# A change to a kernel

A Trainium2 kernel in raw Bass. Each change is traced through the code before it is run; then its result is given, and at the end why.

## The inputs

From the reference program:

~~~python
kernel_name = 'mk_sandwich_d1_jaxref_r8_128839'
_drawn_inputs = setup_inputs
def setup_inputs(seed: int=0):
    np.random.seed(seed)
    _w = jnp.asarray
    def _L0_attn_setup():
        import jax, jax.numpy as jnp
        import numpy as np
        INFTY_APPROX = 1e+30
        ROTARY_BASE = 10000.0
        ATTN_SCALE = 1.0 / 128.0
        def rope(x):
            T, D = (x.shape[-2], x.shape[-1])
            half = D // 2
            pos = jnp.arange(T, dtype=jnp.float32)[:, None]
            freqs = jnp.power(ROTARY_BASE, -jnp.arange(half, dtype=jnp.float32) / half)[None, :]
            rad = pos * freqs
            cos = jnp.cos(rad).astype(x.dtype)
            sin = jnp.sin(rad).astype(x.dtype)
            even, odd = jnp.split(x, 2, axis=-1)
            r_even = even * cos - odd * sin
            r_odd = even * sin + odd * cos
            return jnp.concatenate([r_even, r_odd], axis=-1)
        key = jax.random.key(seed)
        ks = jax.random.split(key, 5)
        B, T, M, H, D = (2, 256, 256, 16, 128)
        stddev = M ** (-0.5)
        return {'x': jax.random.normal(ks[0], (B, T, M), dtype=jnp.float32), 'wq': stddev * jax.random.normal(ks[1], (M, H, D), dtype=jnp.float32), 'wk': stddev * jax.random.normal(ks[2], (M, H, D), dtype=jnp.float32), 'wv': stddev * jax.random.normal(ks[3], (M, H, D), dtype=jnp.float32), 'wo': stddev * jax.random.normal(ks[4], (H, D, M), dtype=jnp.float32)}
    _L0_attn_in = _L0_attn_setup()
    def _L0_ffn_setup():
        import jax, jax.numpy as jnp
        import numpy as np
        ALPHA = 1.702
        LIMIT = 7.0
        TOP_K = 4
        B, S, H = (1, 128, 256)
        E, D = (16, 256)
        key = jax.random.key(seed)
        ks = jax.random.split(key, 7)
        s = 0.02
        return {'hidden_states': jax.random.normal(ks[0], (B, S, H), dtype=jnp.float32), 'router_weight': jax.random.normal(ks[1], (E, H), dtype=jnp.float32) * s, 'router_bias': jax.random.normal(ks[2], (E,), dtype=jnp.float32) * s, 'gate_up_proj': jax.random.normal(ks[3], (E, H, 2 * D), dtype=jnp.float32) * s, 'gate_up_proj_bias': jax.random.normal(ks[4], (E, 2 * D), dtype=jnp.float32) * s, 'down_proj': jax.random.normal(ks[5], (E, D, H), dtype=jnp.float32) * s, 'down_proj_bias': jax.random.normal(ks[6], (E, H), dtype=jnp.float32) * s}
    _L0_ffn_in = _L0_ffn_setup()
    _d = {'L0_attn_x': _L0_attn_in['x'], 'L0_attn_wq': _L0_attn_in['wq'], 'L0_attn_wk': _L0_attn_in['wk'], 'L0_attn_wv': _L0_attn_in['wv'], 'L0_attn_wo': _L0_attn_in['wo'], 'L0_ffn_router_weight': _L0_ffn_in['router_weight'], 'L0_ffn_router_bias': _L0_ffn_in['router_bias'], 'L0_ffn_gate_up_proj': _L0_ffn_in['gate_up_proj'], 'L0_ffn_gate_up_proj_bias': _L0_ffn_in['gate_up_proj_bias'], 'L0_ffn_down_proj': _L0_ffn_in['down_proj'], 'L0_ffn_down_proj_bias': _L0_ffn_in['down_proj_bias']}
    _x0 = _d['L0_attn_x']
    _d['L0_attn_x'] = jax.random.normal(jax.random.fold_in(jax.random.key(seed), 1), (4, 256, 256), dtype=_x0.dtype)
    del _x0
    return _d
def setup_inputs(seed=0):
    import zlib
    import numpy as np
    out = dict(_drawn_inputs(seed))
    spreads = {}
    factors = {}
    for name, (base, spread) in spreads.items():
        noise = np.random.default_rng([zlib.crc32(name.encode()), seed]).standard_normal(out[name].shape)
        drawn = base * np.exp(spread * noise) if base else spread * noise
        out[name] = jnp.asarray(drawn.astype(out[name].dtype))
    for name, factor in factors.items():
        out[name] = (out[name] * factor).astype(out[name].dtype)
    return out
~~~

## The kernel

This version passes the check below. Parts that the changes do not touch are left out, as marked.

~~~python
from contextlib import ExitStack
import numpy as np
import concourse.bass as bass
from concourse import mybir
F32 = mybir.dt.float32
F32R = mybir.dt.float32r
I32 = mybir.dt.int32
U32 = mybir.dt.uint32
ALU = mybir.AluOpType
ACT = mybir.ActivationFunctionType
AX_X = mybir.AxisListType.X
P = 128
B, T, M = 4, 256, 256
H, D = 16, 128
E, DF, TOP = 16, 256, 4
N = B * T
KM = M // P
TILES = N // P
SLOTS = B * H
LEAD = 4
QR = 3
RAW = 3
EPS = 1e-5
# ... lines 24 to 29 stand in the diff
BLANK = E * REGION
XG, XT, AR, YR, SUMS = 9, 2, 3, 5, 3
# ... lines 32 to 34 left out
def block_kernel(nc, x_d, wq_d, wk_d, wv_d, wo_d, rw_d, rb_d, gu_d, gub_d, dn_d, dnb_d,
                 rope_cos_d, rope_sin_d, mask_d, ident_d, out_d):
    ctx = ExitStack()
    with ctx:
        def sb(name, shape, dt=F32):
            return ctx.enter_context(nc.sbuf_tensor(name, shape, dt))
        def sem(name):
            return ctx.enter_context(nc.semaphore(name))
        scopes = [ExitStack()]
        def part(name, shape, dt=F32):
            return scopes[-1].enter_context(nc.sbuf_tensor(name, shape, dt))
        x = sb("x", [P, TILES, M])
        xrow = sb("xrow", [P, TILES, ROW])
        xn = xrow[:, :, 0:M]
        ident = sb("ident", [P, P])
# ... lines 50 to 64 left out
        before = sb("before", [P, P])
        ones = sb("ones", [P, P])
        first_slot = sb("first_slot", [P, E])
        tile_edge = sb("tile_edge", [P, 8])
        up_to = sb("up_to", [P, E, E])
# ... lines 70 to 75 stand in the diff
        wv_h = part("wv_h", [P, H // 2, KM, 2 * D], F32R)
        wv_l = part("wv_l", [P, H // 2, KM, 2 * D], F32R)
        scopes.pop().close()
# ... lines 79 to 102 stand in the diff
        raw_o = [part(f"raw_o{a}", [P, M]) for a in range(2)]
        scopes.pop().close()
        xT = part("xT", [P, KM, T])
# ... lines 106 to 113 left out
        wrec = part("wrec", [P, TILES])
        slots = part("slots", [P, 2, E])
        top_slots = part("top_slots", [P, 2, 8])
# ... lines 117 to 131 stand in the diff
        gate = sb("gate", [P, 2, 2, P])
        glu = sb("glu", [P, 2, 2, P])
# ... lines 134 to 139 left out
        rows_d = nc.dram_tensor("rows_d", (BLANK + P, ROW), F32).ap()
        sum_d = [nc.dram_tensor(f"sum{i}_d", (N + P, M), F32).ap() for i in range(SUMS)]
        bank = [ctx.enter_context(nc.psum_tensor(f"bank{i}", [P, 512], F32)) for i in range(8)]
        ps_qk = bank[0:2]
# ... lines 144 to 156 stand in the diff
        dma_x = [sem(f"dma_x{u}") for u in range(4)]
        dma_ident = sem("dma_ident")
# ... lines 159 to 169 left out
        dma_xg = [sem(f"dma_xg{i}") for i in range(XG)]
        dma_sum = [sem(f"dma_sum{i}") for i in range(SUMS)]
# ... lines 172 to 176 left out
        pool_sin = sem("pool_sin")
# ... lines 178 to 181 left out
        pool_table = sem("pool_table")
# ... lines 183 to 196 left out
        act_start = sem("act_start")
# ... lines 198 to 201 left out
        dve_stat = sem("dve_stat")
# ... lines 203 to 206 left out
        dve_rope = sem("dve_rope")
        dve_max = sem("dve_max")
# ... lines 209 to 211 left out
        dve_taken = sem("dve_taken")
# ... lines 213 to 216 left out
        dve_chosen = sem("dve_chosen")
        dve_shifted = sem("dve_shifted")
        dve_earlier = sem("dve_earlier")
        dve_blank = sem("dve_blank")
        dve_route = sem("dve_route")
# ... lines 222 to 227 stand in the diff
        dve_act = sem("dve_act")
        dve_out = sem("dve_out")
# ... lines 230 to 232 left out
        pe_s = sem("pe_s")
        pe_pT = sem("pe_pT")
        pe_oT = sem("pe_oT")
        pe_v = sem("pe_v")
# ... lines 237 to 239 left out
        pe_rank = sem("pe_rank")
        pe_count = sem("pe_count")
# ... lines 242 to 247 stand in the diff
        NORMS = ([("x", u) for u in range(B)] + [n for u in range(B) for n in (("a", u), ("b", u))]
                 + [("moe", u) for u in range(B)])
# ... lines 250 to 265 left out
        def v_split(eng, g):
            if g < DVE_PAIRS:
# ... lines 268 to 273 stand in the diff
            def load_x(u):
                sp.dma_start(x[:, 2 * u:2 * u + 2, :], x_rows[:, 2 * u:2 * u + 2, :]).then_inc(dma_x[u], 16)
            def load_qk(h):
                sp.dma_start(raw_qk[h % RAW][:, 0, :, :], wq_cols[h]).then_inc(dma_qk[h % RAW], 16)
                sp.dma_start(raw_qk[h % RAW][:, 1, :, :], wk_cols[h]).then_inc(dma_qk[h % RAW], 16)
            def load_v(g):
                sp.dma_start(raw_v[:, :, :], wv_cols[g]).then_inc(dma_v, 16)
            def load_o(h):
                sp.dma_start(raw_o[h % 2][:, :], wo_d[h]).then_inc(dma_o[h % 2], 16)
# ... lines 283 to 324 left out
            for h in range(H - 4, H):
                sp.wait_ge(pool_o, h - 1)
# ... lines 327 to 330 left out
            sp.dma_start(sum_rows[0][:, TILES:TILES + 1, :], blank[:, 0:M].unsqueeze(1)).then_inc(dma_blank, 16)
            for later in range(1, SUMS):
                sp.dma_start(sum_rows[later][:, :, :], blank[:, 0:M].unsqueeze(1).broadcast_to([P, TILES + 1, M])).then_inc(dma_blank, 16)
            start_sum(0)
            start_sum(1)
            for j in range(H // 2):
                sp.wait_ge(pe_qk, SLOTS - H + 2 * j + 2)
                load_gu(j)
                load_gu(E // 2 + j)
                sp.wait_ge(pe_v, (SLOTS - H) // 2 + j + 1)
# ... lines 341 to 354 stand in the diff
                sp.dma_start(sum_a[:, 2 * u:2 * u + 2, :], sum_rows[0][:, 2 * u:2 * u + 2, :]).then_inc(dma_result[u], 16)
                sp.dma_start(sum_b[:, 2 * u:2 * u + 2, :], sum_rows[1][:, 2 * u:2 * u + 2, :]).then_inc(dma_result[u], 16)
                sp.dma_start(sum_c[:, 2 * u:2 * u + 2, :], sum_rows[2][:, 2 * u:2 * u + 2, :]).then_inc(dma_result[u], 16)
            for u in range(4):
                sp.wait_ge(dve_out, u + 1)
                sp.dma_start(out_rows[:, 2 * u:2 * u + 2, :], sum_b[:, 2 * u:2 * u + 2, :]).then_inc(dma_out, 16)
            sp.wait_ge(dma_out, 16 * 4)
        @block.gpsimd
        def _(pool):
            pool.memset(minus_half[:, :], -0.5).then_inc(pool_const, 1)
            pool.wait_ge(pool_const, 1)
            def power(kind, u):
                n = NORMS.index((kind, u))
                cols = slice(2 * n, 2 * n + 2)
                pool.wait_ge(dve_var, n + 1)
                pool.tensor_tensor(rstd[:, cols], var_eps[:, cols], minus_half[:, :], ALU.pow).then_inc(pool_rstd, 1)
                pool.wait_ge(pool_rstd, n + 1)
                pool.tensor_tensor(shift[:, cols], minus_mean[:, cols], rstd[:, cols], ALU.mult).then_inc(pool_shift, 1)
# ... lines 373 to 381 left out
            def times_sine(n):
                pool.wait_ge(act_swap, n + 1)
                v = by_sin[:, n % 2, :].rearrange("p (b t) -> p b t", b=2)
                pool.tensor_tensor(v, v, rope_sin[:, :].unsqueeze(1).broadcast_to([P, 2, T]), ALU.mult).then_inc(pool_sin, 1)
            def scatter(t, k):
                pool.indirect_dma_start(out=rows_d, out_offset=bass.IndirectOffsetOnAxis(
                    ap=slot_of[:, t, k:k + 1].bitcast(U32), axis=0), in_=xrow[:, t, :], in_offset=None).then_inc(dma_scatter, 16)
            def may_scatter(r):
                pool.wait_ge(act_norm, B + r + 1)
                pool.wait_ge(dve_route, r + 1)
                pool.wait_ge(dve_slot, r + 1)
            def tables(part):
                if part == 0:
                    pool.memset(xrow[:, :, M:ROW], 0.0).then_inc(pool_table, 1)
                    pool.iota(first_slot[:, :], [[REGION, E]], base=1, channel_multiplier=0,
                              allow_small_or_imprecise_dtypes=True).then_inc(pool_table, 1)
                    pool.iota(tile_edge[:, :], [[P, 8]], base=0, channel_multiplier=0,
# ... lines 399 to 409 stand in the diff
                    pool.memset(tile_edge[:, 0:1], -1.0).then_inc(pool_table, 1)
            power("x", 0)
# ... lines 412 to 424 left out
            pool.iota(blank[:, TOKEN:TOKEN + 1].bitcast(I32), [[0, 1]], base=N, channel_multiplier=1).then_inc(pool_blank, 1)
            for n in range(SLOTS):
# ... lines 427 to 449 left out
                if b == 2:
                    if h == 0:
                        pool.wait_ge(dma_blank, 16 * (E * REGION // P // FILL_STEP + 1 + SUMS))
# ... lines 453 to 459 left out
                if b == 3:
                    if h == 0:
                        scatter(3, 3)
                    if h == 9:
                        may_scatter(2)
# ... lines 465 to 484 stand in the diff
        def _(sc):
            def copy(out, in_):
# ... lines 487 to 493 left out
            def swap(n):
                sc.wait_ge(pe_qk, n + 1)
                if n >= 2:
                    sc.wait_ge(dve_rope, n - 1)
                copy(by_sin[0:64, n % 2, :], ps_qk[n % 2][64:128, :])
                copy(by_sin[64:128, n % 2, :], ps_qk[n % 2][0:64, :]).then_inc(act_swap, 1)
            def softmax_exp(n):
                sc.wait_ge(dve_max, n + 1)
# ... lines 502 to 521 left out
            def normalise(kind, u, out, src, each_tile=None):
                n = NORMS.index((kind, u))
                sc.wait_ge(pool_shift, n + 1)
                for i in range(2):
                    m = sc.activation(out[:, 2 * u + i, :], src[:, 2 * u + i, :], ACT.Identity,
                                      bias=shift[:, 2 * n + i:2 * n + i + 1], scale=rstd[:, 2 * n + i:2 * n + i + 1])
                    if each_tile is not None:
                        m.then_inc(each_tile, 1)
                if each_tile is None:
                    m.then_inc(act_norm, 1)
            def shift_x(u):
                n = NORMS.index(("a", u))
                sc.wait_ge(pool_shift, n + 1)
                for i in range(2):
                    m = sc.activation(x[:, 2 * u + i, :], x[:, 2 * u + i, :], ACT.Identity, bias=shift[:, 2 * n + i:2 * n + i + 1])
                m.then_inc(act_x, 1)
# ... lines 538 to 543 left out
            def moeT_out(r):
                sc.wait_ge(pe_moeT, r + 1)
                if r:
                    sc.wait_ge(pe_logits, r)
                copy(xT[:, :, :], ps_moeT[r][:, :].rearrange("p (k t) -> p k t", k=KM)).then_inc(act_moeT, 1)
            def expo_out(r):
                sc.wait_ge(dve_shifted, r + 1)
                if r:
                    sc.wait_ge(dve_route, r)
                sc.activation(expo[:, :, :], shifted[:, :, :], ACT.Exp).then_inc(act_small, 1)
            def routeT_out(r):
                sc.wait_ge(pe_routeT, r + 1)
                if r:
                    sc.wait_ge(pe_start, r)
                copy(routeT[:, :], ps_routeT[r][0:E, 0:2 * P]).then_inc(act_routeT, 1)
            def start_out(r):
                sc.wait_ge(pe_start, r + 1)
                if r:
                    sc.wait_ge(dma_start, 16 * r)
                copy(started[:, :, :], ps_start[r][:, :].rearrange("p (s m) -> p s m", s=2)).then_inc(act_start, 1)
# ... lines 564 to 584 left out
            for n in range(SLOTS):
# ... lines 586 to 606 left out
                if b >= 1:
                    if h == 3:
                        normalise("b", b - 1, xn, x)
                    if h == 4:
                        if b == 1:
                            qk_split(sc, H - 1)
                            v_split(sc, H // 2 - 1)
                            sc.wait_ge(pool_o, H)
                        moeT_out(b - 1)
                    if h == 6:
                        expo_out(b - 1)
                    if h == 9:
                        routeT_out(b - 1)
# ... lines 620 to 632 stand in the diff
                    sc.wait_ge(pe_gu, i - XT + 1)
                copy(xgT[:, i % XT, :, :], ps_x[i % 2][:, 0:KM * P].rearrange("p (k t) -> p k t", k=KM)).then_inc(act_xgT, 1)
            def gelu(i):
                sc.wait_ge(dve_gate, i + 1)
                if i >= 2:
# ... lines 638 to 644 stand in the diff
                return e
            def weigh(i, e):
                sc.wait_ge(pe_y, i + 1)
                if i >= YR:
# ... lines 649 to 666 stand in the diff
        def _(dve):
            steps = [0]
            def chain(ins):
                steps[0] += 1
                ins.then_inc(dve_stat, 1)
                dve.wait_ge(dve_stat, steps[0])
# ... lines 673 to 722 left out
            def attn_stats(r):
                dve.wait_ge(pe_r, H * (r + 1))
                row_stats(ps_r[r % 2][:, :].rearrange("p (s m) -> p s m", s=2), "a", r, 0)
            def residual(r):
                n = NORMS.index(("a", r))
                dve.wait_ge(pool_rstd, n + 1)
                for i in range(2):
                    m = dve.scalar_tensor_tensor(out=x[:, 2 * r + i, :], in0=ps_r[r % 2][:, i * M:(i + 1) * M],
                                                 scalar=rstd[:, 2 * n + i:2 * n + i + 1], in1=x[:, 2 * r + i, :],
                                                 op0=ALU.mult, op1=ALU.add)
                m.then_inc(dve_taken, 1)
                dve.wait_ge(dve_taken, r + 1)
                row_stats(x, "b", r)
# ... lines 736 to 741 left out
            def choose(r):
# ... lines 743 to 758 left out
                dve.tensor_tensor(shifted[:, :, :], logits[:, tiles, 0:E], best[:, tiles, 0:1].broadcast_to([P, 2, E]),
                                  ALU.subtract).then_inc(dve_shifted, 1)
                dve.tensor_tensor(chosen[:, tiles, :], marked[:, :, 0:E], logits[:, tiles, 0:E], ALU.not_equal).then_inc(dve_chosen, 1)
                dve.wait_ge(dve_chosen, r + 1)
                chain(dve.tensor_tensor(earlier[:, 2 * r + 1, :], earlier[:, 2 * r, :], chosen[:, 2 * r, :], ALU.add))
                dve.tensor_tensor(earlier[:, 2 * r + 2, :], earlier[:, 2 * r + 1, :], chosen[:, 2 * r + 1, :],
                                  ALU.add).then_inc(dve_earlier, 1)
            def share(r):
                tiles = slice(2 * r, 2 * r + 2)
                dve.wait_ge(act_small, r + 1)
# ... lines 769 to 775 stand in the diff
                tiles = slice(2 * r, 2 * r + 2)
                dve.wait_ge(pe_rank, r + 1)
                chain(dve.tensor_tensor(slots[:, :, :], ps_rank[r].rearrange("p (t e) -> p t e", e=E),
                                        first_slot[:, :].unsqueeze(1).broadcast_to([P, 2, E]), ALU.add))
                chain(dve.tensor_tensor(slots[:, :, :], slots[:, :, :], chosen[:, tiles, :], ALU.mult))
                for t in range(2):
# ... lines 782 to 787 stand in the diff
                                  ALU.subtract).then_inc(dve_qk, 1)
            def low_v(g):
                dve.wait_ge(act_wv, g + 1)
                dve.tensor_tensor(wv_l[:, g, :, :], raw_v[:, :, :], wv_h[:, g, :, :].bitcast(F32), ALU.subtract).then_inc(dve_v, 1)
            def high_o(h):
                dve.wait_ge(dma_o[h % 2], 16 * (h // 2) + 16)
                dve.tensor_copy(wo_h[:, h, :], raw_o[h % 2][:, :]).then_inc(dve_wo, 1)
# ... lines 795 to 813 left out
            for n in range(SLOTS):
# ... lines 815 to 837 left out
                if b >= 1:
# ... lines 839 to 842 left out
                    if h == 5:
                        choose(b - 1)
                    if h == 6:
# ... lines 846 to 880 stand in the diff
                                gu_w[:, bass.ds(e, 1), 0, :].rearrange("p o (d s) -> p (o s) d", s=2)).then_inc(dve_gu, 1)
                return e
            def clamp(i, e):
# ... lines 884 to 896 left out
            def gated(i):
                dve.wait_ge(act_glu, i + 1)
                dve.wait_ge(dve_up, i + 1)
                if i >= AR:
# ... lines 901 to 910 stand in the diff
                gated(i)
# ... lines 912 to 917 left out
            for u in range(4):
                dve.wait_ge(dma_result[u], 16 * SUMS)
# ... lines 920 to 927 left out
        def _(pe):
# ... lines 929 to 985 left out
            def output_rows(n):
# ... lines 987 to 1004 left out
            def turn_x(b):
# ... lines 1006 to 1008 left out
                else:
                    pe.wait_ge(dve_slot, b - 1)
                turn_rows(b, ps_spare[b - 1]).then_inc(pe_xT, 1)
            def turn_moe(r):
                pe.wait_ge(act_norm, APPLIED.index(("b", r)) + 1)
                pe.wait_ge(dve_taken, r + 1)
                turn_rows(r, ps_moeT[r]).then_inc(pe_moeT, 1)
            def small_tables():
# ... lines 1017 to 1021 left out
                for k in range(KM):
                    m = pe.transpose(small[:, (4 + k) * E:(5 + k) * E], rw[:, k * P:(k + 1) * P], ident[0:E, 0:E])
                m.then_inc(pe_small, 1)
            def router_logits(r):
# ... lines 1026 to 1032 stand in the diff
                                      start=(k == 0), stop=(k == KM - 1))
# ... lines 1034 to 1049 stand in the diff
                    m = pe.transpose(ps_routeT[r][0:E, s * P:(s + 1) * P], xrow[:, 2 * r + s, M:M + E], ident[:, :])
                m.then_inc(pe_routeT, 1)
            def start_sums(r):
                pe.wait_ge(act_routeT, r + 1)
                for s in range(2):
                    m = pe.matmul(ps_start[r][:, s * M:(s + 1) * M], routeT[:, s * P:(s + 1) * P], dnb[:, :], start=True, stop=True)
                m.then_inc(pe_start, 1)
            def keep_busy(lhs, rhs, count, out=bank[4]):
                for _ in range(count):
                    pe.matmul(out[:, 0:rhs.shape[-1]], lhs, rhs, start=True, stop=True)
# ... lines 1060 to 1072 left out
            for n in range(SLOTS):
# ... lines 1074 to 1088 left out
                if b >= 1:
                    if h == 4:
                        turn_moe(b - 1)
                    if h == 5:
# ... lines 1093 to 1098 stand in the diff
                    if h == 9:
                        turn_route(b - 1)
# ... lines 1101 to 1123 stand in the diff
                    pe.wait_ge(act_xgT, i - 1)
                for k in range(KM):
                    m = pe.transpose(ps_x[i % 2][:, k * P:(k + 1) * P], xg[:, i % XG, k * P:(k + 1) * P], ident[:, :])
                m.then_inc(pe_xgT, 1)
            def gate_up(i):
# ... lines 1129 to 1133 left out
                for s in range(2):
                    for r in range(2):
                        for k in range(KM):
                            m = pe.matmul(ps_gu[i % 2][:, (2 * s + r) * P:(2 * s + r + 1) * P],
                                          gu_now[:, i % 2, k, s, r * P:(r + 1) * P],
# ... lines 1139 to 1145 stand in the diff
                for r in range(2):
                    m = pe.matmul(ps_y[i % 2][:, 0:M], act[:, i % AR, r, :],
# ... lines 1148 to 1163 stand in the diff
def _tables():
    half = D // 2
# ... lines 1166 to 1168 left out
    mask = np.zeros((P, T), np.float32)
# ... lines 1170 to 1189 left out
~~~

## The check

Each version is built for the chip and then run in the instruction-level simulator with its race detector on. The run must end, and the outputs must be finite and agree with the reference within bounds. A version can fail by a data race, a semaphore race, a deadlock, NaN or inf, wrong values, a read of memory that it has not written, or a refusal by the build. The simulator fills memory that was never written with NaN and refuses most reads of bytes that still belong to an earlier tile.

## Change 1, to the kernel above

~~~diff
--- before.py
+++ after.py
@@ -24,6 +24,7 @@
 NEG = -1e30
 ALPHA, LIMIT = 1.702, 7.0
 TILE_MAX = (N * TOP + E * (P - 1)) // P
+EARLY = ((N - T) * TOP - E * (P - 1) + P - 1) // P
 REGION = N
 ROW = M + 32
 TOKEN = M + E
@@ -70,6 +71,22 @@
         tile_no = sb("tile_no", [P, 1])
         earlier = sb("earlier", [P, TILES + 1, E])
         slot_of = sb("slot_of", [P, TILES, TOP], I32)
+        over = sb("over", [P, E, 8])
+        tiles_of = sb("tiles_of", [P, E])
+        below = sb("below", [P, E, E])
+        end_of = sb("end_of", [P, E])
+        passed = sb("passed", [P, E])
+        skip = sb("skip", [P, E])
+        skipped = sb("skipped", [P, E])
+        plan = sb("plan", [P, 4])
+        table = sb("table", [1, 2 * P], I32)
+        early_table = sb("early_table", [1, 2 * P], I32)
+        full_edge = sb("full_edge", [P, 8])
+        full = sb("full", [P, E])
+        before_end = sb("before_end", [P, E])
+        done = sb("done", [P, E])
+        hop = sb("hop", [P, E])
+        base = sb("base", [P, 2])
         scopes.append(ExitStack())
         qk_h = part("qk_h", [P, H, 2, KM, D], F32R)
         qk_l = part("qk_l", [P, H, 2, KM, D], F32R)
@@ -79,24 +96,24 @@
         gu_w = sb("gu_w", [P, E, KM, 2 * DF])
         dn_w = sb("dn_w", [P, E, 2, M])
         scopes.append(ExitStack())
-        wo_h = part("wo_h", [P, H, M], F32R)
-        wo_l = part("wo_l", [P, H, M], F32R)
         xT_h = part("xT_h", [P, 2, KM, T], F32R)
         xT_l = part("xT_l", [P, 2, KM, T], F32R)
         rope_cos = part("rope_cos", [P, T])
         rope_sin = part("rope_sin", [P, T])
-        mask = part("mask", [P, T])
-        V = part("V", [P, 2, 2, 2 * D])
         by_sin = part("by_sin", [P, 2, 2 * T])
         qkT = part("qkT", [P, QR, 2, T])
         score = part("score", [P, 2, P + T])
         row_bias = part("row_bias", [P, 2, 2])
         row_sum = part("row_sum", [P, 2, 2])
         row_rec = part("row_rec", [P, 2, 2])
+        mask = part("mask", [P, T])
         prob = part("prob", [P, 2, P + T])
         probT = part("probT", [P, P + T])
+        V = part("V", [P, 2, 2, 2 * D])
         oT_h = part("oT_h", [P, 2, T], F32R)
         oT_l = part("oT_l", [P, 2, T], F32R)
+        wo_h = part("wo_h", [P, H, M], F32R)
+        wo_l = part("wo_l", [P, H, M], F32R)
         scopes.append(ExitStack())
         raw_qk = [part(f"raw_qk{a}", [P, 2, KM, D]) for a in range(RAW)]
         raw_v = part("raw_v", [P, KM, 2 * D])
@@ -117,15 +134,6 @@
         routeT = part("routeT", [E, 2 * P])
         started = part("started", [P, 2, M])
         scopes.pop().close()
-        over = sb("over", [P, E, 8])
-        tiles_of = sb("tiles_of", [P, E])
-        below = sb("below", [P, E, E])
-        end_of = sb("end_of", [P, E])
-        passed = sb("passed", [P, E])
-        skip = sb("skip", [P, E])
-        skipped = sb("skipped", [P, E])
-        plan = sb("plan", [P, 4])
-        table = sb("table", [1, 2 * P], I32)
         xg = sb("xg", [P, XG, ROW])
         gu_now = sb("gu_now", [P, 2, KM, 2, DF])
         xgT = sb("xgT", [P, XT, KM, P])
@@ -144,13 +152,15 @@
         ps_s, ps_pT, ps_oT, ps_v = bank[2:6]
         ps_r = bank[6:8]
         ps_spare = [bank[6 + (u + 1) % 2] for u in range(B)]
-        ps_logits = [ps_spare[r + 1][:, 0:2 * E] for r in range(B - 1)] + [bank[0][:, 0:2 * E]]
-        ps_rank = [ps_spare[r + 1][:, 2 * E:4 * E] for r in range(B - 1)] + [bank[1][:, 0:2 * E]]
+        ps_logits = [ps_spare[r + 1][:, 0:2 * E] for r in range(B - 1)] + [bank[7][:, 0:2 * E]]
+        ps_rank = [ps_spare[r + 1][:, 2 * E:4 * E] for r in range(B - 1)] + [bank[6][:, 0:2 * E]]
         ps_moeT = ps_spare[1:] + [bank[6]]
-        ps_routeT = ps_spare[1:] + [bank[3]]
-        ps_start = ps_spare[1:] + [bank[5]]
-        ps_count = bank[2][:, 0:E]
-        ps_table = bank[4]
+        ps_routeT = ps_spare[1:] + [bank[7]]
+        ps_start = ps_spare[1:] + [bank[7]]
+        ps_early_count = ps_spare[B - 1][:, 4 * E:5 * E]
+        ps_early_table = ps_spare[B - 1]
+        ps_count = bank[6][:, 2 * E:3 * E]
+        ps_table = bank[6]
         ps_x = bank[0:2]
         ps_gu = bank[2:4]
         ps_y = bank[4:6]
@@ -222,6 +232,8 @@
         dve_slot = sem("dve_slot")
         dve_plan = sem("dve_plan")
         dve_table = sem("dve_table")
+        dve_early_plan = sem("dve_early_plan")
+        dve_early_table = sem("dve_early_table")
         dve_gu = sem("dve_gu")
         dve_gate = sem("dve_gate")
         dve_up = sem("dve_up")
@@ -242,6 +254,8 @@
         pe_routeT = sem("pe_routeT")
         pe_start = sem("pe_start")
         pe_table = sem("pe_table")
+        pe_early_count = sem("pe_early_count")
+        pe_early_table = sem("pe_early_table")
         pe_xgT = sem("pe_xgT")
         pe_gu = sem("pe_gu")
         pe_y = sem("pe_y")
@@ -268,6 +282,9 @@
                 eng.wait_ge(dve_v, g + 1)
             else:
                 eng.wait_ge(pool_v, g + 1 - DVE_PAIRS)
+        def entry(i, column):
+            t, j = (early_table, i) if i < EARLY else (table, i - EARLY)
+            return t[0:1, column * P + j:column * P + j + 1]
         block = ctx.enter_context(nc.Block())
         @block.sync
         def _(sp):
@@ -341,14 +358,24 @@
                 load_dn(j)
                 load_dn(E // 2 + j)
             start_sum(2)
+            def load_rows(i):
+                row = sp.value_load(entry(i, 1), min_val=0, max_val=BLANK)
+                if i >= XG:
+                    sp.wait_ge(dma_sum[(i - XG) % SUMS], 16 * ((i - XG) // SUMS + 1))
+                sp.dma_start(xg[:, i % XG, :], rows_d[bass.ds(row, P), :]).then_inc(dma_xg[i % XG], 16)
+            sp.wait_ge(dve_early_table, 1)
+            sp.wait_ge(dma_scatter, 16 * (TILES - 2) * TOP)
+            sp.wait_ge(pe_v, SLOTS // 2)
+            sp.wait_ge(pool_sin, SLOTS)
+            sp.wait_ge(dve_rope, SLOTS)
+            sp.wait_ge(pe_s, SLOTS)
+            for i in range(EARLY):
+                load_rows(i)
             start_sum(3)
             sp.wait_ge(dve_table, 1)
             sp.wait_ge(dma_scatter, 16 * TILES * TOP)
-            for i in range(TILE_MAX):
-                row = sp.value_load(table[0:1, P + i:P + i + 1], min_val=0, max_val=BLANK)
-                if i >= XG:
-                    sp.wait_ge(dma_sum[(i - XG) % SUMS], 16 * ((i - XG) // SUMS + 1))
-                sp.dma_start(xg[:, i % XG, :], rows_d[bass.ds(row, P), :]).then_inc(dma_xg[i % XG], 16)
+            for i in range(EARLY, TILE_MAX):
+                load_rows(i)
             for i in range(SUMS):
                 sp.wait_ge(dma_sum[i], 16 * ((TILE_MAX - 1 - i) // SUMS + 1))
             for u in range(4):
@@ -399,11 +426,13 @@
                               allow_small_or_imprecise_dtypes=True).then_inc(pool_table, 1)
                     pool.iota(up_to[:, :, :], [[1, E], [-1, E]], base=0, channel_multiplier=0,
                               allow_small_or_imprecise_dtypes=True).then_inc(pool_table, 1)
+                    pool.iota(full_edge[:, :], [[P, 8]], base=P, channel_multiplier=0,
+                              allow_small_or_imprecise_dtypes=True).then_inc(pool_table, 1)
                     pool.iota(tile_no[:, :], [[0, 1]], base=0, channel_multiplier=1,
                               allow_small_or_imprecise_dtypes=True).then_inc(pool_table, 1)
                     pool.memset(ones[:, :], 1.0).then_inc(pool_table, 1)
                 else:
-                    pool.wait_ge(pool_table, 6)
+                    pool.wait_ge(pool_table, 7)
                     pool.iota(xrow[:, :, TOKEN:TOKEN + 1].bitcast(I32), [[P, TILES], [0, 1]], base=0, channel_multiplier=1).then_inc(pool_table, 1)
                     pool.tensor_scalar(before[:, :], mask[:, P:T], 0.0, None, ALU.is_lt).then_inc(pool_table, 1)
                     pool.tensor_scalar(up_to[:, :, :], up_to[:, :, :], 0.0, None, ALU.is_ge).then_inc(pool_table, 1)
@@ -465,20 +494,27 @@
                     if 9 <= h < 13:
                         scatter(4, h - 9)
                         scatter(5, h - 9)
-            power("a", B - 1)
-            power("b", B - 1)
-            may_scatter(B - 1)
-            for t in (6, 7):
-                for k in range(TOP):
-                    scatter(t, k)
-            pool.wait_ge(dma_start, 16 * B)
-            for i in range(TILE_MAX):
+            def add_rows(i):
                 pool.wait_ge(act_y, i + 1)
                 if i >= SUMS:
                     pool.wait_ge(dma_sum[i % SUMS], 16 * (i // SUMS))
                 pool.indirect_dma_start(out=sum_d[i % SUMS], out_offset=bass.IndirectOffsetOnAxis(
                     ap=xg[:, i % XG, TOKEN:TOKEN + 1].bitcast(U32), axis=0), in_=y[:, i % YR, :], in_offset=None,
                     compute_op=ALU.add).then_inc(dma_sum[i % SUMS], 16)
+            power("a", B - 1)
+            power("b", B - 1)
+            pool.wait_ge(dma_start, 16 * (B - 1))
+            for i in range(3):
+                add_rows(i)
+            may_scatter(B - 1)
+            for t in (6, 7):
+                for k in range(TOP):
+                    scatter(t, k)
+            for i in range(3, EARLY):
+                add_rows(i)
+            pool.wait_ge(dma_start, 16 * B)
+            for i in range(EARLY, TILE_MAX):
+                add_rows(i)
             for u in range(4):
                 power("moe", u)
         @block.scalar
@@ -620,13 +656,6 @@
                     if h == 10:
                         start_out(b - 1)
             oT_high(SLOTS - 1)
-            normalise("b", B - 1, xn, x)
-            moeT_out(B - 1)
-            expo_out(B - 1)
-            routeT_out(B - 1)
-            start_out(B - 1)
-            for u in range(B):
-                shift_x(u)
             def xgT_out(i):
                 sc.wait_ge(pe_xgT, i + 1)
                 if i >= XT:
@@ -638,7 +667,7 @@
                     sc.wait_ge(dve_act, i - 1)
                 sc.activation(glu[:, i % 2, :, :], gate[:, i % 2, :, :], ACT.Gelu_apprx_sigmoid).then_inc(act_glu, 1)
             def place_gu(i):
-                e = sc.value_load(table[0:1, i:i + 1], min_val=0, max_val=E - 1)
+                e = sc.value_load(entry(i, 0), min_val=0, max_val=E - 1)
                 if i >= 2:
                     sc.wait_ge(pe_gu, i - 1)
                 copy(gu_now[:, i % 2, 1, :, :], gu_w[:, bass.ds(e, 1), 1, :].rearrange("p o (d s) -> p (o s) d", s=2)).then_inc(act_gu, 1)
@@ -649,18 +678,41 @@
                     sc.wait_ge(dma_sum[(i - YR) % SUMS], 16 * ((i - YR) // SUMS + 1))
                 sc.activation(y[:, i % YR, :], ps_y[i % 2][:, 0:M], ACT.Copy,
                               scale=xg[:, i % XG, bass.ds(e + M, 1)]).then_inc(act_y, 1)
-            sc.wait_ge(dve_table, 1)
+            sc.wait_ge(dve_early_table, 1)
             sc.wait_ge(dma_gu, 16 * E)
             experts = {0: place_gu(0)}
             xgT_out(0)
-            for i in range(TILE_MAX + 2):
+            for i in range(EARLY + 2):
+                if i + 1 < EARLY:
+                    experts[i + 1] = place_gu(i + 1)
+                    xgT_out(i + 1)
+                if i < EARLY:
+                    gelu(i)
+                if i >= 2:
+                    weigh(i - 2, experts[i - 2])
+                if i == 0:
+                    normalise("b", B - 1, xn, x)
+                if i == 1:
+                    moeT_out(B - 1)
+                if i == 3:
+                    expo_out(B - 1)
+                if i == 4:
+                    routeT_out(B - 1)
+                if i == 5:
+                    start_out(B - 1)
+            sc.wait_ge(dve_table, 1)
+            experts[EARLY] = place_gu(EARLY)
+            xgT_out(EARLY)
+            for i in range(EARLY, TILE_MAX + 2):
                 if i + 1 < TILE_MAX:
                     experts[i + 1] = place_gu(i + 1)
                     xgT_out(i + 1)
                 if i < TILE_MAX:
                     gelu(i)
-                if i >= 2:
+                if i >= EARLY + 2:
                     weigh(i - 2, experts[i - 2])
+            for u in range(4):
+                shift_x(u)
             for u in range(4):
                 normalise("moe", u, sum_a, sum_a, act_moe)
         @block.vector
@@ -769,7 +821,7 @@
                 chain(dve.tensor_tensor(weight[:, :, :], expo[:, :, :], chosen[:, tiles, :], ALU.mult))
                 chain(dve.tensor_reduce(wsum[:, tiles], weight[:, :, :], AX_X, ALU.add))
                 chain(dve.reciprocal(wrec[:, tiles], wsum[:, tiles]))
-                dve.wait_ge(pool_table, 10)
+                dve.wait_ge(pool_table, 11)
                 dve.tensor_tensor(xrow[:, tiles, M:M + E], weight[:, :, :], wrec[:, tiles].unsqueeze(2).broadcast_to([P, 2, E]),
                                   ALU.mult).then_inc(dve_route, 1)
             def place(r):
@@ -782,6 +834,55 @@
                     m = dve.max(top_slots[:, t, :], slots[:, t, :])
                 chain(m)
                 dve.tensor_scalar(slot_of[:, tiles, :], top_slots[:, :, 0:TOP], -1.0, None, ALU.add).then_inc(dve_slot, 1)
+            def plan_early():
+                dve.wait_ge(pe_early_count, 1)
+                chain(dve.tensor_tensor(over[:, :, :], ps_early_count.unsqueeze(2).broadcast_to([P, E, 8]),
+                                        full_edge[:, :].unsqueeze(1).broadcast_to([P, E, 8]), ALU.is_ge))
+                chain(dve.tensor_reduce(full[:, :], over[:, :, :], AX_X, ALU.add))
+                chain(dve.tensor_tensor(below[:, :, :], full[:, :].unsqueeze(1).broadcast_to([P, E, E]), up_to[:, :, :], ALU.mult))
+                chain(dve.tensor_reduce(end_of[:, :], below[:, :, :], AX_X, ALU.add))
+                dve.tensor_tensor(before_end[:, :], full[:, :], end_of[:, :], ALU.subtract)
+                dve.tensor_scalar(skip[:, :], full[:, :], -float(P), float(REGION), ALU.mult, ALU.add)
+                chain(dve.tensor_scalar(passed[:, :], end_of[:, :], tile_no[:, 0:1], None, ALU.is_le))
+                chain(dve.tensor_tensor(skipped[:, :], passed[:, :], skip[:, :], ALU.mult))
+                dve.tensor_reduce(plan[:, 2:3], passed[:, :], AX_X, ALU.add)
+                chain(dve.tensor_reduce(plan[:, 3:4], skipped[:, :], AX_X, ALU.add))
+                dve.tensor_scalar(plan[:, 0:1], plan[:, 2:3], float(E - 1), None, ALU.min)
+                chain(dve.scalar_tensor_tensor(out=plan[:, 1:2], in0=tile_no[:, 0:1], scalar=float(P), in1=plan[:, 3:4],
+                                               op0=ALU.mult, op1=ALU.add))
+                dve.tensor_scalar(plan[:, 1:2], plan[:, 1:2], float(BLANK), None, ALU.min).then_inc(dve_early_plan, 1)
+            def leave_out_early():
+                chain(dve.tensor_scalar(before_end[:, :], before_end[:, :], float(EARLY), 0.0, ALU.add, ALU.max))
+                chain(dve.tensor_tensor(done[:, :], before_end[:, :], full[:, :], ALU.min))
+                dve.tensor_tensor(hop[:, 0:E - 1], done[:, 1:E], done[:, 0:E - 1], ALU.subtract)
+                dve.tensor_scalar(hop[:, E - 1:E], done[:, E - 1:E], -1.0, None, ALU.mult)
+                chain(dve.tensor_scalar(base[:, 1:2], done[:, 0:1], float(P), None, ALU.mult))
+                dve.scalar_tensor_tensor(out=base[:, 0:1], in0=tile_no[:, 0:1], scalar=float(P), in1=base[:, 1:2],
+                                         op0=ALU.mult, op1=ALU.add)
+                chain(dve.tensor_scalar(hop[:, :], hop[:, :], float(P), float(REGION), ALU.mult, ALU.add))
+            def early_table_out():
+                dve.wait_ge(pe_early_table, 1)
+                dve.tensor_copy(early_table[0:1, 0:2 * P], ps_early_table[0:1, 0:2 * P]).then_inc(dve_early_table, 1)
+            def plan_tiles():
+                dve.wait_ge(pe_count, 1)
+                chain(dve.tensor_tensor(over[:, :, :], ps_count.unsqueeze(2).broadcast_to([P, E, 8]),
+                                        tile_edge[:, :].unsqueeze(1).broadcast_to([P, E, 8]), ALU.is_gt))
+                chain(dve.tensor_reduce(tiles_of[:, :], over[:, :, :], AX_X, ALU.add))
+                chain(dve.tensor_tensor(tiles_of[:, :], tiles_of[:, :], done[:, :], ALU.subtract))
+                dve.scalar_tensor_tensor(out=skip[:, :], in0=tiles_of[:, :], scalar=-float(P), in1=hop[:, :],
+                                         op0=ALU.mult, op1=ALU.add)
+                chain(dve.tensor_tensor(below[:, :, :], tiles_of[:, :].unsqueeze(1).broadcast_to([P, E, E]), up_to[:, :, :], ALU.mult))
+                chain(dve.tensor_reduce(end_of[:, :], below[:, :, :], AX_X, ALU.add))
+                chain(dve.tensor_scalar(passed[:, :], end_of[:, :], tile_no[:, 0:1], None, ALU.is_le))
+                chain(dve.tensor_tensor(skipped[:, :], passed[:, :], skip[:, :], ALU.mult))
+                dve.tensor_reduce(plan[:, 2:3], passed[:, :], AX_X, ALU.add)
+                chain(dve.tensor_reduce(plan[:, 3:4], skipped[:, :], AX_X, ALU.add))
+                dve.tensor_scalar(plan[:, 0:1], plan[:, 2:3], float(E - 1), None, ALU.min)
+                chain(dve.tensor_tensor(plan[:, 1:2], base[:, 0:1], plan[:, 3:4], ALU.add))
+                dve.tensor_scalar(plan[:, 1:2], plan[:, 1:2], float(BLANK), None, ALU.min).then_inc(dve_plan, 1)
+            def table_out():
+                dve.wait_ge(pe_table, 1)
+                dve.tensor_copy(table[0:1, 0:2 * P], ps_table[0:1, 0:2 * P]).then_inc(dve_table, 1)
             def low_qk(h):
                 dve.wait_ge(act_qk, h + 1)
                 dve.tensor_tensor(qk_l[:, h, :, :, :], raw_qk[h % RAW][:, :, :, :], qk_h[:, h, :, :, :].bitcast(F32),
@@ -846,35 +947,18 @@
                         share(b - 1)
                     if h == 7:
                         place(b - 1)
+                if b == B - 1:
+                    if h == 8:
+                        plan_early()
+                    if h == 10:
+                        leave_out_early()
+                    if h == 12:
+                        early_table_out()
                 if b < B - 1 and h == 8:
                     xT_low(b + 1, ps_spare[b])
             oT_low(SLOTS - 1)
-            attn_stats(B - 1)
-            residual(B - 1)
-            choose(B - 1)
-            share(B - 1)
-            place(B - 1)
-            def plan_tiles():
-                dve.wait_ge(pe_count, 1)
-                chain(dve.tensor_tensor(over[:, :, :], ps_count.unsqueeze(2).broadcast_to([P, E, 8]),
-                                        tile_edge[:, :].unsqueeze(1).broadcast_to([P, E, 8]), ALU.is_gt))
-                chain(dve.tensor_reduce(tiles_of[:, :], over[:, :, :], AX_X, ALU.add))
-                chain(dve.tensor_tensor(below[:, :, :], tiles_of[:, :].unsqueeze(1).broadcast_to([P, E, E]), up_to[:, :, :], ALU.mult))
-                chain(dve.tensor_reduce(end_of[:, :], below[:, :, :], AX_X, ALU.add))
-                dve.tensor_scalar(skip[:, :], tiles_of[:, :], -float(P), float(REGION), ALU.mult, ALU.add)
-                chain(dve.tensor_scalar(passed[:, :], end_of[:, :], tile_no[:, 0:1], None, ALU.is_le))
-                chain(dve.tensor_tensor(skipped[:, :], passed[:, :], skip[:, :], ALU.mult))
-                dve.tensor_reduce(plan[:, 2:3], passed[:, :], AX_X, ALU.add)
-                chain(dve.tensor_reduce(plan[:, 3:4], skipped[:, :], AX_X, ALU.add))
-                dve.tensor_scalar(plan[:, 0:1], plan[:, 2:3], float(E - 1), None, ALU.min)
-                chain(dve.scalar_tensor_tensor(out=plan[:, 1:2], in0=tile_no[:, 0:1], scalar=float(P), in1=plan[:, 3:4],
-                                               op0=ALU.mult, op1=ALU.add))
-                dve.tensor_scalar(plan[:, 1:2], plan[:, 1:2], float(BLANK), None, ALU.min).then_inc(dve_plan, 1)
-                dve.wait_ge(pe_table, 1)
-                dve.tensor_copy(table[0:1, 0:2 * P], ps_table[0:1, 0:2 * P]).then_inc(dve_table, 1)
-            plan_tiles()
             def place_gu(i):
-                e = dve.value_load(table[0:1, i:i + 1], min_val=0, max_val=E - 1)
+                e = dve.value_load(entry(i, 0), min_val=0, max_val=E - 1)
                 if i >= 2:
                     dve.wait_ge(pe_gu, i - 1)
                 dve.tensor_copy(gu_now[:, i % 2, 0, :, :],
@@ -901,10 +985,29 @@
                     dve.wait_ge(pe_y, i - AR + 1)
                 dve.scalar_tensor_tensor(out=act[:, i % AR, :, :], in0=up[:, i % 2, :, :], scalar=1.0 + LIMIT,
                                          in1=glu[:, i % 2, :, :], op0=ALU.min, op1=ALU.mult).then_inc(dve_act, 1)
-            dve.wait_ge(dve_table, 1)
+            dve.wait_ge(dve_early_table, 1)
             dve.wait_ge(dma_gu, 16 * E)
             experts = {0: place_gu(0)}
-            for i in range(TILE_MAX):
+            attn_stats(B - 1)
+            for i in range(EARLY):
+                if i + 1 < EARLY:
+                    experts[i + 1] = place_gu(i + 1)
+                if i == 0:
+                    residual(B - 1)
+                clamp(i, experts[i])
+                gated(i)
+                if i == 2:
+                    choose(B - 1)
+                if i == 3:
+                    share(B - 1)
+                    place(B - 1)
+                if i == 4:
+                    plan_tiles()
+                if i == 5:
+                    table_out()
+            dve.wait_ge(dve_table, 1)
+            experts[EARLY] = place_gu(EARLY)
+            for i in range(EARLY, TILE_MAX):
                 if i + 1 < TILE_MAX:
                     experts[i + 1] = place_gu(i + 1)
                 clamp(i, experts[i])
@@ -1026,7 +1129,7 @@
                 pe.wait_ge(act_moeT, r + 1)
                 pe.wait_ge(dve_small, 1)
                 if r == B - 1:
-                    pe.wait_ge(dve_rope, SLOTS)
+                    pe.wait_ge(dve_taken, B)
                 for t in range(2):
                     for k in range(KM):
                         m = pe.matmul(ps_logits[r][:, t * E:(t + 1) * E], xT[:, k, t * P:(t + 1) * P], rwT[:, k, :],
@@ -1034,16 +1137,29 @@
                 m.then_inc(pe_logits, 1)
             def ranks(r):
                 tiles = slice(2 * r, 2 * r + 2)
-                pe.wait_ge(pool_table, 10)
+                pe.wait_ge(pool_table, 11)
                 pe.wait_ge(dve_earlier, r + 1)
                 pe.matmul(ps_rank[r], before[:, :], chosen[:, tiles, :].rearrange("p t e -> p (t e)"), start=True, stop=False)
                 pe.matmul(ps_rank[r], ones[:, :], earlier[:, tiles, :].rearrange("p t e -> p (t e)"),
                           start=False, stop=True).then_inc(pe_rank, 1)
+            def early_counts():
+                pe.matmul(ps_early_count, ones[:, :], earlier[:, TILES - 2, :], start=True, stop=True).then_inc(pe_early_count, 1)
+            def early_plan():
+                pe.wait_ge(dve_early_plan, 1)
+                pe.wait_ge(act_start, B - 1)
+                for c in range(2):
+                    m = pe.matmul(ps_early_table[0:1, c * P:(c + 1) * P], plan[:, c:c + 1], ident[:, :], start=True, stop=True)
+                m.then_inc(pe_early_table, 1)
             def counts():
                 pe.matmul(ps_count, ones[:, :], earlier[:, TILES, :], start=True, stop=True).then_inc(pe_count, 1)
             def turn_route(r):
                 pe.wait_ge(dve_route, r + 1)
-                pe.wait_ge(dve_slot, r + 1)
+                if r == B - 1:
+                    pe.wait_ge(dve_chosen, r + 1)
+                else:
+                    pe.wait_ge(dve_slot, r + 1)
+                if r == B - 2:
+                    pe.wait_ge(dve_early_plan, 1)
                 if r < B - 2:
                     pe.wait_ge(dve_xT, r + 3)
                 for s in range(2):
@@ -1093,6 +1209,11 @@
                         router_logits(b - 1)
                     if h == 6:
                         ranks(b - 1)
+                if b == B - 1:
+                    if h == 6:
+                        early_counts()
+                    if h == 11:
+                        early_plan()
                 if b < B - 1 and h == 8:
                     turn_x(b + 1)
                 if b >= 1:
@@ -1101,23 +1222,11 @@
                     if h == 10:
                         start_sums(b - 1)
                 weigh_values(n)
-            output_rows(SLOTS - 1)
-            spare = up_to[:, :, :].rearrange("p a b -> p (a b)")
-            keep_busy(ident[:, :], spare, 13)
-            turn_moe(B - 1)
-            keep_busy(ident[:, :], spare, 2)
-            router_logits(B - 1)
-            keep_busy(ident[:, :], spare, 4)
-            ranks(B - 1)
-            counts()
-            turn_route(B - 1)
-            start_sums(B - 1)
-            keep_busy(ident[:, :], spare, 2)
-            pe.wait_ge(dve_plan, 1)
-            for c in range(2):
-                m = pe.matmul(ps_table[0:1, c * P:(c + 1) * P], plan[:, c:c + 1], ident[:, :], start=True, stop=True)
-            m.then_inc(pe_table, 1)
-            keep_busy(ident[:, :], spare, 22, bank[7])
+            def table_rows():
+                pe.wait_ge(dve_plan, 1)
+                for c in range(2):
+                    m = pe.matmul(ps_table[0:1, c * P:(c + 1) * P], plan[:, c:c + 1], ident[:, :], start=True, stop=True)
+                m.then_inc(pe_table, 1)
             def turn_tile(i):
                 pe.wait_ge(dma_xg[i % XG], 16 * (i // XG + 1))
                 if i >= 2:
@@ -1139,7 +1248,7 @@
                                           xgT[:, i % XT, k, :], start=(k == 0), stop=(k == KM - 1))
                 m.then_inc(pe_gu, 1)
             def down(i):
-                e = pe.value_load(table[0:1, i:i + 1], min_val=0, max_val=E - 1)
+                e = pe.value_load(entry(i, 0), min_val=0, max_val=E - 1)
                 pe.wait_ge(dve_act, i + 1)
                 if i >= 2:
                     pe.wait_ge(act_y, i - 1)
@@ -1148,16 +1257,39 @@
                                   dn_w[:, bass.ds(e, 1), r, :].rearrange("p o m -> p (o m)"),
                                   start=(r == 0), stop=(r == 1))
                 m.then_inc(pe_y, 1)
-            pe.wait_ge(act_start, B)
+            pe.wait_ge(dve_early_table, 1)
+            pe.wait_ge(dve_rope, SLOTS)
+            pe.wait_ge(dve_max, SLOTS)
+            turn_tile(0)
+            output_rows(SLOTS - 1)
+            pe.wait_ge(dma_dn, 16 * E)
+            for i in range(EARLY + 2):
+                if i + 1 < EARLY:
+                    turn_tile(i + 1)
+                if i < EARLY:
+                    gate_up(i)
+                if i == 2:
+                    turn_moe(B - 1)
+                if i == 3:
+                    router_logits(B - 1)
+                if i == 4:
+                    ranks(B - 1)
+                    counts()
+                if i >= 2:
+                    down(i - 2)
+                if i == 5:
+                    turn_route(B - 1)
+                if i == 6:
+                    table_rows()
+                    start_sums(B - 1)
             pe.wait_ge(dve_table, 1)
-            pe.wait_ge(dma_dn, 16 * E)
-            turn_tile(0)
-            for i in range(TILE_MAX + 2):
+            turn_tile(EARLY)
+            for i in range(EARLY, TILE_MAX + 2):
                 if i + 1 < TILE_MAX:
                     turn_tile(i + 1)
                 if i < TILE_MAX:
                     gate_up(i)
-                if i >= 2:
+                if i >= EARLY + 2:
                     down(i - 2)
 _INS = ["L0_attn_x", "L0_attn_wq", "L0_attn_wk", "L0_attn_wv", "L0_attn_wo", "L0_ffn_router_weight", "L0_ffn_router_bias",
         "L0_ffn_gate_up_proj", "L0_ffn_gate_up_proj_bias", "L0_ffn_down_proj", "L0_ffn_down_proj_bias"]
~~~

### Trace

1. Hunks in order.
- Constants: adds `EARLY`.
- SBUF: `over` through `table` become permanent, with new `early_table`, `full_edge`, `full`, `before_end`, `done`, `hop`, `base`. Scoped parts are reordered so `wo_h`, `wo_l` come last.
- PSUM: the r = 3 routing views and the count and table views move to banks 6 and 7. Early views go in bank 6.
- Semaphores: four early ones. `entry` picks a table.
- SP: `load_rows`, nine early loads, then `start_sum(3)` and the rest.
- Pool: one more iota, so 10 becomes 11. `add_rows` is split 3 / scatters / 6 / rest.
- ACT, DVE, PE: routing of group 3 is woven into the early expert loop. `shift_x` moves behind the expert loops and the `keep_busy` calls of the tail go.

2. Constants. `EARLY = (768*4 - 16*127 + 127)//128 = 1167//128 = 9`. `TILE_MAX = 6128//128 = 47`. After three groups, 3072 pairs leave at least 1040 in full tiles, which is 9 tiles. Nine full tiles therefore always exist, and 38 entries remain for the second table.

3. Early plan arithmetic. `full_edge` is 128..1024, and `is_ge` counts full tiles. A tile's row is `128*tile + sum(REGION - 128*full)` over passed experts, which is the expert's region plus its local tile. All 128 rows there are filled by groups 0..2, because `dma_scatter` is awaited at `16*6*4 = 384`.

4. Second plan. `before_end` is minus the exclusive prefix. Adding 9, clamping at 0 and taking min with `full` gives the tiles taken early. `hop[e] = 128*(done[e+1]-done[e]) + REGION` telescopes from `base = 128*tile + 128*done[0]`, so expert e begins at `e*REGION + 128*done[e]`. The last hop uses `-done[E-1]`, so excess tiles land at or above `BLANK` and are clipped there. The values hold.

5. Same-engine hazards on DVE. `before_end` and `skip` are unchained but a chained operation follows before any use. `hop` is followed by the chained `base[:, 1:2]` before it is reread. The overwrite of `plan` in `plan_tiles` follows `dve.wait_ge(pe_early_table, 1)`, so PE has finished reading it.

6. SBUF overlay, bytes from the scope's start, taking no padding. xT_h/xT_l end at 8192, ropes at 10240, by_sin at 14336, qkT at 20480, score at 23552, mask about 24624, prob 27696, probT 29232, V 33328, oT_h 35376, oT_l 37424, wo to 70192. On top: xg to 10368, gu_now to 18560, xgT to 20608, gate to 22656, glu to 24704. The buffers after that are left out.
Does xg hit live data? SP awaits `pe_v` 32, `pool_sin` 64, `dve_rope` 64, which covers xT, ropes and by_sin. gu_now and xgT hit by_sin, qkT and score. ACT reaches them after `oT_high(63)` and DVE after `oT_low(63)`, and both depend on PE's last scores. Only oT and wo are still read by `output_rows(63)`. `y`, if it reaches oT_h, is first written after `pe_y`, which PE issues later. This closes for the printed buffers.

7. Space. Permanent growth is about 4.2 KiB. The large known parts are 98304 for gu_w/dn_w, 70192 + 10240 for the scope, and about 25 KB permanent, near 204 KB in all. Lines 50-64 are left out, so the total cannot be formed; the limit is near 213 KB.

8. First PE accesses. `turn_tile(0)` writes bank 0 after `dve_rope` 64. `gate_up(0)` writes bank 2 after `dve_max` 64. Banks 4 and 5 are first written by `down(0)` and `down(1)`, after `output_rows(63)`.

9. Deadlock, early loop. PE i=0 turns tile 1, so ACT's `xgT_out(1)` proceeds. DVE's `residual(3)` needs Pool's `power("a",3)`, which needs only DVE statistics. ACT normalises at i=0, PE `turn_moe` follows at i=2, and ACT `moeT_out` at i=1 waits for it with `gelu(1)` already issued. PE `router_logits` is at i=3 and DVE `choose` at the end of i=2. `gate_up(3)` needs `dve_gu` 4, which DVE issued at the start of i=2.

10. Continuing, middle and last trips. ACT `expo_out` at i=3 feeds DVE `share` at i=3, and PE `ranks` at i=4 feeds `place`. `gate_up(4)` needs `dve_gu` 5, given at the start of DVE i=3. PE `turn_route` at i=5 unblocks ACT `routeT_out` at i=4. PE i=6 needs `act_gu` 7, given at ACT i=5 before `start_out`. `table_out` at DVE i=5 waits for PE i=6, whose `gate_up(6)` has `dve_gu` 7 already. `weigh(8)` needs `add_rows(3)`, which follows the scatters and `act_y` 4. No cycle appears.

11. Is the wait on `dma_start` at 48 ambiguous? `start_out(3)` itself waits 48 before it raises `act_start` to 4. If the left-out `start_sum` waits on `act_start`, its fourth DMA cannot contribute. The early scatter wait at 384 is safe too: tiles 6 and 7 scatter only after `act_y` 3, which needs SP to have passed that wait.

12. DRAM overlap. Loads 6..8 may be in flight while tiles 6, 7 scatter into `rows_d`. Full tiles occupy slots below the counts, and the new scatters go above them, so bytes are disjoint. `start_sum(3)` writes sum rows of tokens 768..1023 while early adds hit tokens below 768, again disjoint. A checker that took an indirect DMA as covering the whole tensor could object, though.

13. PSUM bank 6. `early_plan` waits `dve_early_plan` and `act_start` 3. `turn_route(2)` waits `dve_early_plan`. `turn_moe(3)` waits `dve_taken` 4, which DVE gives after `early_table_out`. `table_rows` waits `dve_plan`. What separates `early_counts()` from DVE's read of `ps_rank[2]`? The count writes columns 64:80 of bank 6 right after `pe_rank` rises, and `place(2)` reads columns 32:64 once it sees that. No semaphore orders them in the printed lines. `counts()` beside `place(3)` is the same, at 32:48 against 0:32. "PSUM — Partial Sum Buffer" in the Trainium skill says a PE write and a VectorE read of one bank and quadrant collide only when simultaneous. PE issues the 16-column matmul straight behind `ranks`, while DVE must first see the semaphore. Bytes are disjoint and the rank group is closed, so clearing written-bits harms nothing. A bank-level order check would still flag it.

14. Bank 7. `turn_route(3)` replaces `dve_slot` with `dve_chosen`. Bank 7 then holds only logits, whose reads end before `chosen` is made. `start_sums(3)` waits `act_routeT` 4. `router_logits(3)` waits `dve_taken` 4, after `residual` has read bank 7. These close.

15. In the attention loop, PE h=9 now waits for DVE h=8 work, one step later than before. The surrounding bodies are left out, so the slack cannot be shown.

16. Weighing. Arithmetic, overlay and loop order hold. The riskiest new access is the bank 6 count beside the rank read, closed by bytes and likely by time but by no wait. Next is the unordered but disjoint DRAM traffic. The forecast is a pass, with a data race as the main alternative.

Verdict before the run: it passes the check (chance of passing: 66 in 100).

### Result

The version failed with a data race.

~~~text
PsumBankConflict: PSUM bank conflict (core 0): DVE READ(bank6) and the earlier PE WRITE(bank6) both use PSUM bank 6, partitions 0-31, and nothing orders them: the earlier instruction is PE instruction #2120 and engine DVE is only synchronized with PE instructions through #2119.
Prior Instruction I-10848 :  PE Matmult out=[dt.float32@bank6_set+32:[[512, 128], [1, 16]]] in=[dt.float32@earlier_set+128:[[144, 128], [1, 16]], dt.float32@ones_set:[[128, 128], [1, 128]]] start_tensor_calc=True stop_tensor_calc=True tile_size=(128, 128) tile_position=(0, 0)  update:S[pe_count]++1
Current Instruction I-5964 : DVE TensorTensor wait:S[pe_rank]>=4 out=[dt.float32@slots_set:[[32, 128], [1, 32]]] in=[dt.float32@bank6_set:[[512, 128], [1, 32]], dt.float32@first_slot_set:[[16, 128], [0, 2], [1, 16]]] op=AluOpType.add  update:S[dve_stat]++1
~~~

## Trying a fix

Step 13 found it: PE #2120 is `counts()` at bank 6 column 32; `place(3)`, released by `pe_rank` 4, orders DVE only through #2119. `early_counts()` beside `place(2)` is the same slip. DVE must await each count; PE then needs no added wait.

~~~diff
--- before.py
+++ after.py
@@ -828,4 +828,8 @@
                 tiles = slice(2 * r, 2 * r + 2)
                 dve.wait_ge(pe_rank, r + 1)
+                if r == B - 2:
+                    dve.wait_ge(pe_early_count, 1)
+                if r == B - 1:
+                    dve.wait_ge(pe_count, 1)
                 chain(dve.tensor_tensor(slots[:, :, :], ps_rank[r].rearrange("p (t e) -> p t e", e=E),
                                         first_slot[:, :].unsqueeze(1).broadcast_to([P, 2, E]), ALU.add))
~~~

Both rank reads now come after the count in their bank, and the next printed writes to bank 6 wait for `dve_slot` or `dve_plan`. Each count follows its `ranks` on PE with no wait between, so no cycle arises; no buffer or increment is added. The main risk is a hidden fault in the later tail: indirect adds beside `start_sum(3)`, scatters beside loads, or bank 7 reuse. Chance of passing: 79 in 100.

The patched version passed the check.

The run bears out that DVE's wait on `pe_count` orders the reported pair; the patched version was not run on a chip. It cures the fault, giving up at most the overlap of each count with its rank read. "DVE must await each count" is too strong: a PE wait on `dve_slot` 4 before `counts()` would order that pair too. That `early_counts()` beside `place(2)` "is the same slip" is not shown: part of the DVE code there is left out, and no run tested the `pe_early_count` wait alone.

## Why change 1 failed

Two engines' accesses to one PSUM bank and quadrant must be ordered, whatever columns they touch: the message applies this rule, and the Trainium skill's PSUM page gives it. Before the change, `ps_rank[3]` and `ps_count` sat in `bank[1]` and `bank[2]`.

On a chip an overlap in time raises `PSUM_COLLISION`, disjoint columns included, with mostly wrong read data; whether these short accesses overlap is not run.

The trace in hindsight. Step 13 found the pair: "No semaphore orders them", and for `counts()` beside `place(3)`, "is the same". It then let disjoint bytes and a guess about DVE's semaphore delay stand in for an order, and step 16 repeated "closed by bytes and likely by time but by no wait". Neither is an ordering, and the check fails a version for a data race. Step 13's own words, "A bank-level order check would still flag it", pointed to a failure, but the verdict was a pass.

Step 13 also treated the two pairs alike. The message names group 3 alone. For `early_counts()` the DVE code between h 6 and 7 is partly not printed, so an order through another PE semaphore there is possible; the patched version orders it anyway. Step 12's worry about indirect DRAM traffic being taken as whole-tensor did not come true: the patched version leaves that traffic as it was and passed.

To carry over. When a change moves several small PSUM results into one bank, check that every two accesses by different engines to one bank and quadrant are ordered through semaphores, whether the reader waits for the write or the writer waits for the read; disjoint columns and short times order nothing.
